# A change to a kernel

A Trainium2 kernel in raw Bass. Each change is traced through the code before it is run; then its result is given, and at the end why.

## The inputs

From the reference program:

~~~python
kernel_name = 'mk_adj_resnorm_d4_adj_r2_419e8f'
~~~

The reference program's inputs, by name, type and shape:

~~~text
x: float32 [64, 128, 256]
adj: float32 [64, 128, 128]
nodemask: bool [64, 128]
L0_gnn_W_qkv: float32 [256, 1536]
L0_gnn_W_out: float32 [512, 256]
L0_gnn_b_out: float32 [256]
L1_gnn_W1: float32 [512, 256]
L1_gnn_b1: float32 [512]
L1_gnn_gamma: float32 [512]
L1_gnn_beta: float32 [512]
L1_gnn_W2: float32 [256, 512]
L1_gnn_b2: float32 [256]
L2_gnn_Wv: float32 [256, 256]
L2_gnn_bv: float32 [256]
L2_gnn_aw: float32 [512, 1]
L2_gnn_ab: float32 [1]
L2_gnn_Wk: float32 [3, 256, 256]
L2_gnn_bk: float32 [3, 256]
L3_gnn_W: float32 [256, 512]
~~~

## The kernel

This version passes the check below. Parts that the changes do not touch are left out, as marked.

~~~python
from contextlib import ExitStack
import concourse.bass as bass
from concourse import mybir
F32 = mybir.dt.float32
F32R = mybir.dt.float32r
BF16 = mybir.dt.bfloat16
U8 = mybir.dt.uint8
ALU = mybir.AluOpType
ACT = mybir.ActivationFunctionType
AX_X = mybir.AxisListType.X
AX_XY = mybir.AxisListType.XY
P = 128
# ... lines 13 to 21 left out
def gnn_stack_kernel(nc, x, adj, nodemask, W_qkv, W_out, b_out, W1, b1, gamma, beta, W2, b2,
                     Wv, bv, aw, ab, Wk, bk, W3, out):
    NG, N, D = x.shape
    G = 2
    ITERS = NG // G
    DC = D // P
    INNER = HEADS * DH
# ... lines 29 to 31 left out
    QKB = 2 * INNER // P
    SCALE = float(DH) ** -0.5
    VX = DH + 1
    assert N == P and D == 256 and DHID == 512 and INNER == 512 and QKB == 8
    ctx = ExitStack()
    with ctx:
# ... lines 38 to 40 left out
        place = [arena_base]
        def at(name, shape, dt=F32, keep=True):
            size = 1
            for n in shape[1:]:
                size *= n
            size *= {F32: 4, F32R: 4, BF16: 2, U8: 1}[dt]
            t = nc.alloc_sbuf_tensor_at(name, shape, dt, offset=place[0])
            place[0] += (size + 31) // 32 * 32
            assert place[0] <= arena_base + free - 32, (name, place[0])
            return t
        def pair(name, shape):
            return at(name + "_hi", shape, F32R), at(name + "_lo", shape, F32R)
        ident = at("ident", [P, P])
        wqk = pair("wqk", [P, DC, 2, HEADS, DH])
        wvo = pair("wvo", [P, DC, INNER + D])
        wout = pair("wout", [P, IC, D])
        w1t = pair("w1t", [P, DC, DHID])
        w2t = pair("w2t", [P, HC, D])
        wk01 = pair("wk01", [P, DC, 2, D])
        wk2 = pair("wk2", [P, DC, D + 2])
        wi = pair("wi", [P, DC, P])
        w3t = pair("w3t", [P, DC, 2, D])
        bout_bc = at("bout_bc", [P, D])
        b1_bc = at("b1_bc", [P, DHID])
        b2_bc = at("b2_bc", [P, D])
        bk_bc = at("bk_bc", [P, D])
        bw_bc = at("bw_bc", [P, D])
        mask33 = at("mask33", [P, NG])
        gate_c = at("gate_c", [P, 1])
        mask_ab = at("mask_ab", [P, 4])
        mhalf = at("mhalf", [P, 1])
        eps_c = at("eps_c", [P, 1])
        vext = at("vext", [P, G, HEADS, VX])
        z2 = pair("z2", [P, G, D + 2])
        wone = at("wone", [P, G, 2])
        mrow_l = at("mrow_l", [P, G, P], BF16)
        mrow_r = at("mrow_r", [P, G, P], BF16)
        xin = at("xin", [P, G, D])
# ... lines 79 to 85 stand in the diff
        aT = pair("aT", [P, G, P])
        HT = at("HT", [P, G, P])
        BHT = at("BHT", [P, G, P])
        DHn = at("DHn", [P, G, P])
# ... lines 90 to 98 stand in the diff
        osb = at("osb", [P, HEADS, DH])
        oT = pair("oT", [P, G, IC, P])
        ys0 = at("ys0", [P, G, D])
        ysb = at("ysb", [P, G, D])
        x1 = at("x1", [P, G, D])
        x2 = at("x2", [P, G, D])
        x3 = at("x3", [P, G, D])
        xout = at("xout", [P, G, D])
        resid = at("resid", [P, G, D])
        x1_twice = at("x1_twice", [P, G, D])
        axT = pair("axT", [P, G, DC, P])
        hid = at("hid", [P, G, DHID])
        hT = pair("hT", [P, G, HC, P])
        z01 = at("z01", [P, G, 2, D])
        e1 = at("e1", [P, G, P])
        e2 = at("e2", [P, G, P])
        al = at("al", [P, G, P])
        alT = pair("alT", [P, G, P])
        yv = at("yv", [P, G, D])
        yT = pair("yT", [P, G, D])
        za = at("za", [P, G, D])
        zb = pair("zb", [P, G, D])
        m33 = at("m33", [P, G])
        cnt = at("cnt", [P, G])
        Be = at("Be", [P, G])
        degf = at("degf", [P, G])
        degb = at("degb", [P, G])
        dcol = at("dcol", [P, G, 2])
        dpos = at("dpos", [P, G])
        dsafe = at("dsafe", [P, G])
        drec = at("drec", [P, G])
        Dn = at("Dn", [P, G])
        rA = at("rA", [P, G])
        m8 = at("m8", [P, G, HEADS])
        rl = at("rl", [P, G, 2, HEADS // 2])
        sj = at("sj", [P, G, 2])
        den = at("den", [P, G])
        rden = at("rden", [P, G])
        NORM0, NORMH, NORM1, NORM2, NORM3 = range(5)
# ... lines 138 to 144 stand in the diff
        wout_raw = at("wout_raw", [P, IC, D])
        w1_raw = at("w1_raw", [P, HC, D])
        w2_raw = at("w2_raw", [P, DC, DHID])
        w3_raw = at("w3_raw", [P, DC, 2 * D])
        wk_raw = at("wk_raw", [P, 3, DC, D])
        wv2_raw = at("wv2_raw", [P, DC, D])
        aw_bc = at("aw_bc", [P, 2, D])
        bv_bc = at("bv_bc", [P, D])
        ab_bc = at("ab_bc", [P, 1])
        bk_raw = at("bk_raw", [P, 3, D])
        gamma_c = at("gamma_c", [P, HC])
        beta_c = at("beta_c", [P, HC])
        beta_bc = at("beta_bc", [P, HC, P])
        wvT = at("wvT", [P, IC, D])
        w2T_raw = at("w2T_raw", [P, HC, D])
        prod = at("prod", [P, 2, DC, D])
        wji = at("wji", [P, 2, DC])
        bprod = at("bprod", [P, 2, D])
# ... lines 163 to 169 stand in the diff
            return ctx.enter_context(nc.semaphore(name))
        ld_wqkv, ld_wout, ld_w1, ld_w2, ld_w3, ld_wk, ld_wv, ld_gate, ld_vec, ld_mask, ld_gb = (
            sem(n) for n in ("ld_wqkv", "ld_wout", "ld_w1", "ld_w2", "ld_w3", "ld_wk", "ld_wv", "ld_gate",
                             "ld_vec", "ld_mask", "ld_gb"))
        ident_ok = sem("ident_ok")
        pool_const = sem("pool_const")
        set_flat = sem("set_flat")
        set_maskf = sem("set_maskf")
        set_beta = sem("set_beta")
        set_prod = sem("set_prod")
        set_wji = sem("set_wji")
        set_pe = sem("set_pe")
        set_copy = sem("set_copy")
        set_hi = sem("set_hi")
        set_lo = sem("set_lo")
        set_small = sem("set_small")
        x_in, a_in, m_in, y_out = (sem(n) for n in ("x_in", "a_in", "m_in", "y_out"))
        (pe_adjT, pe_xT0, pe_qk, pe_D, pe_v, pe_vo, pe_DHT, pe_AT, pe_S, pe_PT, pe_PV, pe_OT, pe_y0) = (
            sem("pe_" + n) for n in ("adjT", "xT0", "qk", "D", "v", "vo", "DHT", "AT", "S", "PT", "PV", "OT", "y0"))
        (act_adjT, act_xT0, act_gate, act_qk, act_v, act_vo, act_DHT, act_AT, act_exp, act_PT, act_OT,
         act_gT, act_adjTb, act_mrow, act_mbc) = (
            sem("act_" + n) for n in ("adjT", "xT0", "gate", "qk", "v", "vo", "DHT", "AT", "exp", "PT", "OT",
                                        "gT", "adjTb", "mrow", "mbc"))
        (dve_xT0, dve_HT, dve_wone, dve_m33, dve_Be, dve_Dn, dve_DH, dve_vo, dve_sub, dve_O, dve_OT, dve_y0, dve_mv0,
         dve_deg, dve_x1) = (sem("dve_" + n) for n in ("xT0", "HT", "wone", "m33", "Be", "Dn", "DH", "vo", "sub", "O", "OT", "y0",
                                                "mv0", "deg", "x1"))
        (pool_resid0, pool_BHT, pool_gate, pool_gT, pool_rs0) = (
            sem("pool_" + n) for n in ("resid0", "BHT", "gate", "gT", "rs0"))
        (pe_ax, pe_h, pe_hT, pe_y1, pe_xT2, pe_Z01, pe_Z2, pe_si, pe_T1, pe_T2, pe_xT3, pe_Z3, pe_T3) = (
            sem("pe_" + n) for n in ("ax", "h", "hT", "y1", "xT2", "Z01", "Z2", "si", "T1", "T2", "xT3", "Z3", "T3"))
        (act_ax, act_relu, act_hT, act_xT2, act_Z01, act_Z2, act_E, act_Y, act_xT3, act_za, act_zb,
         act_u, act_aT, act_x1, act_al) = (
            sem("act_" + n) for n in ("ax", "relu", "hT", "xT2", "Z01", "Z2", "E", "Y", "xT3", "za", "zb", "u",
                                        "aT", "x1", "al"))
        (dve_ax, dve_hb, dve_mvh, dve_hT, dve_mv1, dve_xT2, dve_Z2, dve_sj, dve_al, dve_Y, dve_Yl, dve_o2,
         dve_mv2, dve_xT3, dve_zb, dve_o3, dve_mv3, dve_hn, dve_x2, dve_x3,
         dve_alw) = (
            sem("dve_" + n) for n in ("ax", "hb", "mvh", "hT", "mv1", "xT2", "Z2", "sj", "al", "Y", "Yl", "o2",
                                      "mv2", "xT3", "zb", "o3", "mv3", "hn", "x2", "x3",
                                      "alw"))
        (pool_resid1, pool_rsh, pool_rs1, pool_rs2, pool_aT, pool_z0, pool_Yl, pool_out) = (
            sem("pool_" + n) for n in ("resid1", "rsh", "rs1", "rs2", "aT", "z0", "Yl", "out"))
        dve_fstep, dve_bstep, pool_fstep, pool_bstep = (
            sem(n) for n in ("dve_fstep", "dve_bstep", "pool_fstep", "pool_bstep"))
        DVE_FSTEPS, DVE_BSTEPS, POOL_FSTEPS, POOL_BSTEPS = 7 + 3 * G, 4 + 9 * G, 1 + G, 2 + 4 * G
        class Steps:
            def __init__(self, eng, counter, i, per_group):
                self.eng, self.counter, self.i, self.per_group, self.n = eng, counter, i, per_group, 0
# ... lines 218 to 221 left out
            def wait(self, n):
                self.eng.wait_ge(self.counter, self.i * self.per_group + n)
# ... lines 224 to 233 left out
        SET_WVT, SET_W2T, SET_W1, SET_W3, SET_WVO, SET_BW, SET_MASK = 1, 2, 3, 4, 5, 6, 7
        FIRST_FROM_PSUM = len(splits)
        for c in range(DC):
            splits.append((PS[:, 2 + c, :], w1t[0][:, c], w1t[1][:, c], None, (set_pe, SET_W1)))
        for c in range(DC):
            splits.append((PS[:, 4 + c, :].rearrange("p (t o) -> p t o", t=2), w3t[0][:, c], w3t[1][:, c], None,
                           (set_pe, SET_W3)))
        FIRST_FROM_SBUF = len(splits)
        splits.append((wout_raw[:], wout[0][:], wout[1][:], None, (ld_wout, 16)))
        for k in range(2):
            splits.append((wk_raw[:, k], wk01[0][:, :, k, :], wk01[1][:, :, k, :], None, (ld_wk, 48)))
        splits.append((wk_raw[:, 2], wk2[0][:, :, 0:D], wk2[1][:, :, 0:D], None, (ld_wk, 48)))
        FIRST_DERIVED = len(splits)
        splits.append((PS[:, bQ, :].rearrange("p (c d) -> p c d", c=DC), wvo[0][:, :, INNER:], wvo[1][:, :, INNER:],
                       None, (set_pe, SET_WVO)))
        for k in range(HC):
            splits.append((w2T_raw[:, k], w2t[0][:, k], w2t[1][:, k], gamma_c[:, k:k + 1], (set_copy, 2)))
        splits.append((wji[:, 0, :], wk2[0][:, :, D], wk2[1][:, :, D], None, (set_wji, 1)))
        for c in range(DC):
            splits.append((wji[:, 1, c:c + 1].to_broadcast([P, P]), wi[0][:, c, :], wi[1][:, c, :], None,
                           (set_wji, 1)))
        N_SPLITS = len(splits)
        N_COPIES = 4
        N_SMALL = 3
        xg = x.rearrange("g n d -> n g d")
        ag = adj.rearrange("g n m -> n g m")
        og = out.rearrange("g n d -> n g d")
        mask_rows = nodemask.rearrange("(i g) n -> i (g n)", g=G)
        def set_up_done(eng):
            eng.wait_ge(set_hi, N_SPLITS)
            eng.wait_ge(set_lo, N_SPLITS)
            eng.wait_ge(set_copy, N_COPIES)
            eng.wait_ge(set_small, N_SMALL)
            eng.wait_ge(pool_const, 13)
            eng.wait_ge(ld_vec, 16 * 3)
        dve_past, pool_past = sem("dve_past"), sem("pool_past")
        def settle(eng):
            eng.sem_inc(dve_past if eng is nc.vector else pool_past, 1)
        block = ctx.enter_context(nc.Block())
        @block.sync
        def _(sp):
            sp.dma_start(wqkv_raw[:].rearrange("p c h t d -> p c (h t d)"),
                         W_qkv.rearrange("(c p) n -> p c n", p=P)).then_inc(ld_wqkv, 16)
# ... lines 277 to 282 stand in the diff
            sp.dma_start(bk_raw[:], bk.partition_broadcast(P)).then_inc(ld_gate, 16)
# ... lines 284 to 294 stand in the diff
                sp.wait_ge(dve_deg, i + 1)
                sp.wait_ge(dve_DH, i * G + G)
                sp.wait_ge(pool_resid0, i + 1)
                sp.wait_ge(act_mbc, i + 1)
                sp.wait_ge(act_mrow, i * 2 + 2)
# ... lines 300 to 306 stand in the diff
                used(j + 1)
                load_group(j + 2)
                store_group(j)
            store_group(ITERS - 2)
            store_group(ITERS - 1)
            sp.wait_ge(y_out, 16 * ITERS)
        @block.tensor
        def _(pe):
            def mm3(dst, lhs, rhs, start=True, stop=True):
                pe.matmul(dst, lhs[0], rhs[0], start=start, stop=False)
                pe.matmul(dst, lhs[0], rhs[1], start=False, stop=False)
                return pe.matmul(dst, lhs[1], rhs[0], start=False, stop=stop)
            def both(t, *index):
                return t[0][index], t[1][index]
            A = slice(None)
            def set_up():
                pe.wait_ge(ident_ok, 2)
                pe.wait_ge(set_flat, 1)
                for k in range(IC):
                    for c in range(DC):
                        last = pe.transpose(PS[:, bA + k // 2, (k % 2) * D + c * P:(k % 2) * D + (c + 1) * P],
                                            wv_flat[:, c, k * P:(k + 1) * P], ident[:])
                last.then_inc(set_pe, 1)
                pe.wait_ge(ld_w2, 16)
                for k in range(HC):
                    for c in range(DC):
                        last = pe.transpose(PS[:, bQ + k // 2, (k % 2) * D + c * P:(k % 2) * D + (c + 1) * P],
                                            w2_raw[:, c, k * P:(k + 1) * P], ident[:])
                last.then_inc(set_pe, 1)
                pe.wait_ge(ld_w1, 16)
                for c in range(DC):
                    for k in range(HC):
                        last = pe.transpose(PS[:, 2 + c, k * P:(k + 1) * P], w1_raw[:, k, c * P:(c + 1) * P], ident[:])
                last.then_inc(set_pe, 1)
                pe.wait_ge(ld_w3, 16)
                for c in range(DC):
                    for t in range(2):
                        for o in range(DC):
                            last = pe.transpose(PS[:, 4 + c, t * D + o * P:t * D + (o + 1) * P],
# ... lines 346 to 351 stand in the diff
                        last = pe.matmul(PS[:, bQ, c * D:(c + 1) * D], wvT[:, k, c * P:(c + 1) * P], wout_raw[:, k, :],
                                         start=(k == 0), stop=(k == IC - 1))
                last.then_inc(set_pe, 1)
                pe.wait_ge(set_beta, 1)
                for k in range(HC):
                    last = pe.matmul(PS[:, bR, 0:D], beta_bc[:, k, :], w2T_raw[:, k, :],
# ... lines 358 to 364 stand in the diff
                    pe.wait_ge(dve_o2, j * G + 1)
                for g in range(G):
                    last = pe.transpose(PS[:, bA, g * P:(g + 1) * P], adj_in[:, g, :], ident[:])
                last.then_inc(pe_adjT, 1)
            def xT0_(i):
                pe.wait_ge(x_in, i * 16 + 16)
                pe.wait_ge(dve_O, i * G)
                for c in range(DC):
                    for g in range(G):
                        last = pe.transpose(PS[:, bE, (c * G + g) * P:(c * G + g + 1) * P],
                                            xin[:, g, c * P:(c + 1) * P], ident[:])
                last.then_inc(pe_xT0, 1)
            def qk_(i, k):
                bank = (bC, bD)[k % 2]
                if k == 0:
                    pe.wait_ge(act_xT0, i + 1)
                    pe.wait_ge(dve_xT0, i + 1)
# ... lines 382 to 386 left out
                for m in range(2 * k, 2 * k + 2):
                    t, h = m // 4, 2 * (m % 4)
                    for c in range(DC):
                        last = mm3(PS[:, bank, (m % 2) * G * P:(m % 2 + 1) * G * P],
                                   both(wqk, A, c, t, slice(h, h + 2)), both(xT0, A, c),
                                   start=(c == 0), stop=(c == DC - 1))
                last.then_inc(pe_qk, 1)
            def D_(i):
# ... lines 395 to 398 left out
                for g in range(G):
                    last = pe.matmul(PS[:, bA, 2 * g:2 * g + 2], HT[:, g, :], wone[:, g, :], start=True, stop=True)
                last.then_inc(pe_D, 1)
            def v_(i, g):
                bv_, bo_ = ((bB, bD), (bE, bC))[g]
                for c in range(DC):
                    last = mm3(PS[:, bv_, :], both(xT0, A, c, g), both(wvo, A, c, slice(0, INNER)),
# ... lines 406 to 408 left out
                for c in range(DC):
                    last = mm3(PS[:, bo_, 0:D], both(xT0, A, c, g), both(wvo, A, c, slice(INNER, INNER + D)),
                               start=(c == 0), stop=(c == DC - 1))
                last.then_inc(pe_vo, 1)
            def DHT_(i):
                pe.wait_ge(dve_DH, i * G + G)
                for g in range(G):
                    last = pe.transpose(PS[:, bA, g * P:(g + 1) * P], DHn[:, g, :], ident[:])
                last.then_inc(pe_DHT, 1)
            def AT_(i):
                pe.wait_ge(act_DHT, i + 1)
                pe.wait_ge(pool_BHT, i * G + G)
                for g in range(G):
                    last = pe.matmul(PS[:, bA, g * P:(g + 1) * P], BHT[:, g, :], DHT[:, g, :], start=True, stop=True)
                last.then_inc(pe_AT, 1)
            def S_(i, t):
# ... lines 425 to 429 left out
                banks = ((bB, bD), (bC, bE))[t]
# ... lines 431 to 435 left out
                for k in range(HEADS // 2):
                    for par in range(2):
                        p = par * DH
                        last = pe.matmul(PS[:, banks[par], k * P:(k + 1) * P], qk[p:p + DH, k, t, :],
                                         qk[p:p + DH, QKB // 2 + k, t, :], start=False,
                                         stop=(k == HEADS // 2 - 1), skip_group_check=True)
                last.then_inc(pe_S, 1)
            def PT_(i, t):
                pe.wait_ge(act_exp, i * G + t + 1)
                for h in range(HEADS):
                    last = pe.transpose(PS[:, (bB, bD)[h // 4], (h % 4) * P:(h % 4 + 1) * P], prob[:, t, h, :],
                                        ident[:])
# ... lines 448 to 458 left out
            def OT_(i, t, j):
# ... lines 460 to 462 left out
                for k in range(IC):
                    last = pe.transpose(PS[:, bP, k * P:(k + 1) * P], osb[:, 2 * k:2 * k + 2, :], ident[:])
                last.then_inc(pe_OT, 1)
            def W_(i, t):
# ... lines 467 to 470 left out
                dst = PS[:, (bB, bD)[t], 0:D]
# ... lines 472 to 474 left out
            def ax_(j, g, n):
# ... lines 476 to 479 left out
                for c in range(DC):
                    last = pe.matmul(PS[:, (bP, bA)[g], c * P:(c + 1) * P], x1[:, g, c * P:(c + 1) * P], AT[:, g, :],
# ... lines 482 to 505 left out
            def xT2_(j):
                pe.wait_ge(dve_x2, j * G + G)
                for c in range(DC):
                    for g in range(G):
                        last = pe.transpose(PS[:, bR, (c * G + g) * P:(c * G + g + 1) * P],
                                            x2[:, g, c * P:(c + 1) * P], ident[:])
                last.then_inc(pe_xT2, 1)
            def xT3_(j, g):
                pe.wait_ge(dve_x3, j * G + g + 1)
                for c in range(DC):
                    last = pe.transpose(PS[:, (bQ, bR)[g], c * P:(c + 1) * P], x3[:, g, c * P:(c + 1) * P], ident[:])
                last.then_inc(pe_xT3, 1)
            def Z_(j, g, i):
# ... lines 519 to 527 left out
                for c in range(DC):
                    last = mm3(PS[:, (bQ, bA)[g], 0:D + 2], both(xT2, A, c, g), both(wk2, A, c),
# ... lines 530 to 542 left out
            def T2_(j, g):
                pe.wait_ge(act_Y, j * G + g + 1)
                pe.wait_ge((dve_Yl, pool_Yl)[g], j + 1)
                mm3(PS[:, (bA, bQ)[g], 0:D], both(alT, A, g), both(yT, A, g)).then_inc(pe_T2, 1)
            def Z3_(j, g):
                pe.wait_ge(act_xT3, j * G + g + 1)
                pe.wait_ge(dve_xT3, j * G + g + 1)
                for c in range(DC):
                    last = mm3(PS[:, (bP, bA)[g], :], both(xT2, A, c, g), both(w3t, A, c),
# ... lines 552 to 559 left out
            def group(i, j, n):
# ... lines 561 to 613 left out
                    adjT_(n, j)
                if B:
                    xT3_(j, 0)
                    xT3_(j, 1)
                if L:
                    qk_(n, 0)
                if B:
                    Z3_(j, 0)
                    Z3_(j, 1)
                    T3_(j, 0)
                if F:
                    ax_(i, 0, n)
                if L:
                    qk_(n, 1)
                if B:
                    T3_(j, 1)
                if F:
# ... lines 631 to 637 stand in the diff
                group(j + 1, j, j + 2)
            group(ITERS - 1, ITERS - 2, None)
            group(None, ITERS - 1, None)
        @block.scalar
        def _(act):
            act.dma_start(mask8[:], nodemask).then_inc(ld_mask, 16)
            act.dma_start(beta_c[:], beta.rearrange("(k p) -> p k", p=P), allow_slow_non_contiguous=True).then_inc(ld_gb, 16)
            act.dma_start(gamma_c[:], gamma.rearrange("(k p) -> p k", p=P), allow_slow_non_contiguous=True).then_inc(ld_gb, 16)
            act.dma_start(wv2_raw[:], Wv.rearrange("(c p) n -> p c n", p=P)).then_inc(ld_wv, 16)
            copy = ACT.Copy
            def set_up():
                def move(dst, src, n):
                    act.wait_ge(set_pe, n)
                    act.activation(dst, src, copy).then_inc(set_copy, 1)
                for n, (src, hi, lo, factor, (ready, value)) in enumerate(splits):
# ... lines 653 to 658 stand in the diff
                    else:
# ... lines 660 to 666 stand in the diff
                act.activation(adjT[:].rearrange("p g n -> p (g n)"), PS[:, bA, 0:G * P], copy).then_inc(act_adjT, 1)
            def xT0_(i):
                act.wait_ge(pe_xT0, i + 1)
                act.activation(xT0[0][:].rearrange("p c g n -> p (c g n)"), PS[:, bE, :], copy).then_inc(act_xT0, 1)
            def gate_(i):
                act.wait_ge(act_adjT, i + 1)
                act.wait_ge(pool_gT, i)
                act.activation(gate[:], adjT[:], ACT.Exp, scale=-1.0).then_inc(act_gate, 1)
            def mask_(i):
                act.wait_ge(m_in, i * 16 + 16)
                act.wait_ge(pe_S, i * G)
                act.wait_ge(pool_gate, i)
                for dst, a in ((mrow_l, 0), (mrow_r, 2)):
                    act.activation(dst[:].rearrange("p g n -> p (g n)"), mask_bc8[:], ACT.Identity,
                                   bias=mask_ab[:, a + 1:a + 2], scale=mask_ab[:, a:a + 1]).then_inc(act_mrow, 1)
                act.activation(mbc[:], mask_bc8[:], copy).then_inc(act_mbc, 1)
            def gT_(i):
                act.wait_ge(pool_gate, i + 1)
                act.activation(gT[0][:], gate[:], copy).then_inc(act_gT, 1)
            def carry(i):
                act.wait_ge(dve_al, i * G)
                act.wait_ge(pool_aT, i)
                act.activation(adjTb[:], adjT[:], copy).then_inc(act_adjTb, 1)
            def qk_(i, k):
                act.wait_ge(pe_qk, i * 4 + k + 1)
                act.activation(qk[:, 2 * k:2 * k + 2].rearrange("p m g n -> p (m g n)"),
                               PS[:, (bC, bD)[k % 2], :], copy).then_inc(act_qk, 1)
            def v_(i, g):
                bv_, bo_ = ((bB, bD), (bE, bC))[g]
# ... lines 696 to 701 left out
            def DHT_(i):
                act.wait_ge(pe_DHT, i + 1)
                act.activation(DHT[:].rearrange("p g n -> p (g n)"), PS[:, bA, 0:G * P], copy).then_inc(act_DHT, 1)
            def AT_(i):
                act.wait_ge(pe_AT, i + 1)
                act.activation(AT[:].rearrange("p g n -> p (g n)"), PS[:, bA, 0:G * P], copy).then_inc(act_AT, 1)
# ... lines 708 to 710 left out
            def PT_(i, t):
                act.wait_ge(pe_PT, i * G + t + 1)
                act.activation(probT[:].rearrange("p (b k) n -> p b (k n)", b=2), PS[:, bB:bD + 1, :], copy)\
# ... lines 714 to 727 left out
            def ax_(j, g):
                act.wait_ge(pe_ax, j * G + g + 1)
                act.activation(axT[0][:, g].rearrange("p c n -> p (c n)"), PS[:, (bP, bA)[g], 0:D], copy)\
# ... lines 731 to 749 left out
            def Z2_(j, g):
                act.wait_ge(pe_Z2, j * G + g + 1)
                act.wait_ge(dve_sj, j * G + g + 1)
                act.activation(z2[0][:, g, 0:D], PS[:, (bQ, bA)[g], 0:D], copy).then_inc(act_Z2, 1)
            def E_(j, g):
                act.wait_ge(pe_si, j + 1)
                act.wait_ge(dve_sj, j * G + g + 1)
                src = PS[:, bP, g * P:(g + 1) * P]
                act.activation(e1[:, g], src, ACT.Exp, bias=sj[:, g, 0:1]).then_inc(act_E, 1)
                act.activation(e2[:, g], src, ACT.Exp, bias=sj[:, g, 1:2], scale=SLOPE).then_inc(act_E, 1)
# ... lines 760 to 765 left out
            def Z3_(j, g):
                act.wait_ge(pe_Z3, j * G + g + 1)
                act.activation(zb[0][:, g], PS[:, (bP, bA)[g], D:2 * D], copy).then_inc(act_zb, 1)
                act.activation(za[:, g], PS[:, (bP, bA)[g], 0:D], copy).then_inc(act_za, 1)
            def group(i, j, n):
# ... lines 771 to 823 left out
                    xT0_(n)
                    adjT_(n)
                if B:
                    xT3_(j, 0)
                    xT3_(j, 1)
                if L:
                    qk_(n, 0)
                if B:
                    Z3_(j, 0)
                    Z3_(j, 1)
                if F:
                    x1_(i, 0)
                    ax_(i, 0)
                if L:
                    qk_(n, 1)
                if F:
                    ax_(i, 1)
# ... lines 841 to 847 stand in the diff
                group(j + 1, j, j + 2)
            group(ITERS - 1, ITERS - 2, None)
            group(None, ITERS - 1, None)
        @block.vector
        def _(dve):
            def f32(t):
                return t.bitcast(F32)
            def set_up():
                dve.wait_ge(ld_wqkv, 16)
                dve.tensor_copy(wv_flat[:].rearrange("p c (h d) -> p c h d", h=HEADS), wqkv_raw[:, :, :, 2, :])\
                    .then_inc(set_flat, 1)
                def rows():
                    dve.wait_ge(ld_mask, 16)
                    dve.tensor_scalar(maskf[:], mask8[:], MIX, None, ALU.mult).then_inc(set_maskf, 1)
                    dve.wait_ge(ld_gb, 32)
                    dve.tensor_copy(beta_bc[:], beta_c[:].unsqueeze(2).to_broadcast([P, HC, P])).then_inc(set_beta, 1)
                def gate_vectors():
                    dve.wait_ge(set_prod, 2)
                    dve.tensor_reduce(wji[:], prod[:], AX_X, ALU.add).then_inc(set_wji, 1)
                    dve.wait_ge(set_prod, 3)
                    dve.tensor_reduce(bsum[:], bprod[:], AX_XY, ALU.add).then_inc(set_small, 1)
                    dve.wait_ge(set_small, 1)
                    dve.tensor_tensor(gate_c[:], bsum[:], ab_bc[:], ALU.add).then_inc(set_small, 1)
                    dve.tensor_reduce(bk_bc[:], bk_raw[:].rearrange("p k d -> p d k"), AX_X, ALU.add).then_inc(set_small, 1)
                for n, (src, hi, lo, factor, (ready, value)) in enumerate(splits):
                    if n == FIRST_FROM_PSUM:
# ... lines 874 to 879 stand in the diff
                    dve.wait_ge(ready, value)
                    if factor is None:
                        dve.tensor_tensor(lo, src, f32(hi), ALU.subtract).then_inc(set_lo, 1)
                    else:
                        dve.scalar_tensor_tensor(lo, src, factor, f32(hi), ALU.mult, ALU.subtract).then_inc(set_lo, 1)
            def low_part(lo, src, hi, hi_ready, value, done):
                dve.wait_ge(hi_ready, value)
                dve.tensor_tensor(lo, src, f32(hi), ALU.subtract).then_inc(done, 1)
            def stats(step, src, n, g, done):
                aggregate(step, step.count(dve.bn_stats(st[:, n, g], src)), n, g, done)
            def aggregate(step, counted, n, g, done):
                step.wait(counted)
                settle(dve)
                dve.bn_aggr(mv[:, n, g], st[:, n, g]).then_inc(done, 1)
            def normalise(dst, src, n, g, scale_ready, value, done):
                dve.wait_ge(scale_ready, value)
                dve.tensor_scalar(dst, src, mv[:, n, g, 0:1], rs[:, n, g, 1:2], ALU.subtract, ALU.mult)\
                    .then_inc(done, 1)
            def front(i):
                step = Steps(dve, dve_fstep, i, DVE_FSTEPS)
                counted = {}
                def xT0_():
                    low_part(xT0[1][:].rearrange("p c g n -> p (c g n)"), PS[:, bE, :],
                             xT0[0][:].rearrange("p c g n -> p (c g n)"), act_xT0, i + 1, dve_xT0)
                def incidence():
                    dve.wait_ge(act_adjT, i + 1)
                    dve.tensor_scalar(HT[:], adjT[:], 0.0, None, ALU.not_equal).then_inc(dve_HT, 1)
                    dve.tensor_copy(wone[:, :, 0:1], adjT[:, :, 0:1]).then_inc(dve_wone, 1)
                    dve.tensor_copy(m33[:], mask33[:, bass.ds(i * G, G)]).then_inc(dve_m33, 1)
                def counts():
# ... lines 910 to 913 left out
                    dve.wait_ge(a_in, i * 16 + 16)
                    dve.tensor_reduce(degf[:], adj_in[:], AX_X, ALU.add).then_inc(dve_deg, 1)
                def Dn_():
                    dve.wait_ge(pe_D, i + 1)
                    step.done(dve.tensor_copy(dcol[:].rearrange("p g t -> p (g t)"), PS[:, bA, 0:2 * G]))
# ... lines 919 to 925 left out
                    for g in range(G):
                        dve.tensor_scalar(DHn[:, g], adj_in[:, g], 0.0, Dn[:, g:g + 1], ALU.not_equal, ALU.mult)\
                            .then_inc(dve_DH, 1)
                def vo_(g):
                    dve.wait_ge(act_vo, i * G + g + 1)
                    dve.scalar_tensor_tensor(vo[1][:, g], PS[:, (bD, bC)[g], 0:D], m33[:, g:g + 1], f32(vo[0][:, g]),
                                             ALU.mult, ALU.subtract).then_inc(dve_vo, 1)
                def scores(t):
                    dve.wait_ge(pe_S, i * G + t + 1)
                    return (PS[:, bB:bD + 1, :], PS[:, bC:bE + 1, :])[t].rearrange("p b (h n) -> p b h n", n=P)
# ... lines 936 to 938 left out
                def sub_(t):
                    s = scores(t)
                    m = m8[:, t].rearrange("p (b h) -> p b h", b=2).unsqueeze(3).to_broadcast([P, 2, HEADS // 2, P])
                    dve.tensor_tensor(prob[:, t].rearrange("p (b h) n -> p b h n", b=2), s, m, ALU.subtract)\
# ... lines 943 to 957 left out
                def y0_(t):
                    dve.wait_ge(pe_y0, i * G + t + 1)
                    dve.wait_ge(pool_resid0, i + 1)
                    dve.tensor_tensor(ys0[:, t], PS[:, (bB, bD)[t], 0:D], ys0[:, t], ALU.add).then_inc(dve_y0, 1)
# ... lines 962 to 969 left out
            def back(j):
                step = Steps(dve, dve_bstep, j, DVE_BSTEPS)
                counted = {}
                def ax_(g):
                    low_part(axT[1][:, g].rearrange("p c n -> p (c n)"), PS[:, (bP, bA)[g], 0:D],
# ... lines 975 to 1000 left out
                def Z_(g):
                    s = PS[:, (bQ, bA)[g], D:D + 1]
# ... lines 1003 to 1005 left out
                def z2_(g):
                    low_part(z2[1][:, g, 0:D], PS[:, (bQ, bA)[g], 0:D], z2[0][:, g, 0:D], act_Z2, j * G + g + 1,
# ... lines 1008 to 1015 left out
                def all_(g):
                    dve.wait_ge(act_al, j * G + g + 1)
                    dve.wait_ge(dve_alw, j * G + g + 1)
                    dve.tensor_tensor(alT[1][:, g], al[:, g], f32(alT[0][:, g]), ALU.subtract).then_inc(dve_al, 1)
# ... lines 1020 to 1031 left out
                def o2_(g):
                    dve.wait_ge(pe_T2, j * G + g + 1)
                    dve.wait_ge(pool_z0, j * G + g + 1)
                    dve.scalar_tensor_tensor(ysb[:, g], PS[:, (bA, bQ)[g], 0:D], rden[:, g:g + 1], z01[:, g, 0],
# ... lines 1036 to 1050 left out
                def zb_(g):
                    dve.wait_ge(act_za, j * G + g + 1)
                    low_part(zb[1][:, g], PS[:, (bP, bA)[g], D:2 * D], zb[0][:, g], act_zb, j * G + g + 1, dve_zb)
# ... lines 1054 to 1062 left out
            def group(i, j, n):
# ... lines 1064 to 1160 left out
                    mv0_(1)
                if B:
                    zb_(0)
                if F:
                    x1_(1)
                if B:
                    zb_(1)
                    o3_(0)
                if F:
                    back(i)[1](0)
                    back(i)[1](1)
                if B:
                    o3_(1)
                if F:
                    assert fstep.n == DVE_FSTEPS, fstep.n
                if B:
# ... lines 1177 to 1183 stand in the diff
                group(j + 1, j, j + 2)
            group(ITERS - 1, ITERS - 2, None)
            group(None, ITERS - 1, None)
        @block.gpsimd
        def _(pool):
            def set_up():
                pool.memset(ident[:], 0.0).then_inc(ident_ok, 1)
                pool.wait_ge(ident_ok, 1)
                pool.affine_select(out=ident[:], in_=ident[:], compare_op=ALU.not_equal, fill=1.0, base=0,
                                   pattern=[[-1, P]], channel_multiplier=1).then_inc(ident_ok, 1)
                pool.dma_start(bout_bc[:], b_out.partition_broadcast(P)).then_inc(ld_vec, 16)
                pool.dma_start(b1_bc[:], b1.partition_broadcast(P)).then_inc(ld_vec, 16)
                pool.dma_start(b2_bc[:], b2.partition_broadcast(P)).then_inc(ld_vec, 16)
                pool.memset(vext[:, :, :, DH:VX], 1.0 / MIX).then_inc(pool_const, 1)
                pool.memset(z2[0][:, :, D:D + 2].bitcast(F32), 1.0).then_inc(pool_const, 1)
                pool.memset(z2[1][:, :, D:D + 2].bitcast(F32), 0.0).then_inc(pool_const, 1)
                pool.memset(wone[:, :, 1:2], 1.0).then_inc(pool_const, 1)
# ... lines 1201 to 1209 left out
                        last = pool.memset(mask_ab[base:base + rows, col:col + 1], second)
                    last.then_inc(pool_const, 1)
                pool.wait_ge(pool_const, 11)
                for base in (0, DH):
                    for col, first in enumerate((BIG, -BIG, 0.0, 1.0)):
                        last = pool.memset(mask_ab[base:base + 1, col:col + 1], first)
                    last.then_inc(pool_const, 1)
                pool.wait_ge(pool_const, 13)
                pool.wait_ge(ld_wv, 16)
                pool.wait_ge(ld_gate, 16 * 4)
                for t in range(2):
                    pool.tensor_tensor(prod[:, t], wv2_raw[:], aw_bc[:, t:t + 1, :].to_broadcast([P, DC, D]), ALU.mult)\
                        .then_inc(set_prod, 1)
                pool.tensor_tensor(bprod[:], aw_bc[:], bv_bc[:].unsqueeze(1).to_broadcast([P, 2, D]), ALU.mult)\
                    .then_inc(set_prod, 1)
                for n, (src, hi, lo, factor, (ready, value)) in enumerate(splits):
                    if FIRST_FROM_SBUF <= n < FIRST_DERIVED:
                        pool.wait_ge(set_hi, n + 1)
                        pool.wait_ge(ready, value)
                        pool.tensor_tensor(lo, src, hi.bitcast(F32), ALU.subtract).then_inc(set_lo, 1)
            def scale(step, n, g, ready, value, graphs=1):
                pool.wait_ge(ready, value)
                gs = slice(g, g + graphs)
                step.done(pool.tensor_tensor(rs[:, n, gs, 0], mv[:, n, gs, 1], eps_c[:].to_broadcast([P, graphs]),
                                             ALU.add))
                return pool.tensor_tensor(rs[:, n, gs, 1], rs[:, n, gs, 0], mhalf[:].to_broadcast([P, graphs]),
                                          ALU.pow)
            def front(i):
                step = Steps(pool, pool_fstep, i, POOL_FSTEPS)
                def operator():
                    pool.wait_ge(dve_Be, i + 1)
                    settle(pool)
                    for g in range(G):
                        pool.tensor_scalar(BHT[:, g], HT[:, g], Be[:, g:g + 1], None, ALU.mult)\
                            .then_inc(pool_BHT, 1)
                def resid_():
                    pool.wait_ge(x_in, i * 16 + 16)
                    pool.tensor_tensor(ys0[:], xin[:], bout_bc[:].unsqueeze(1).to_broadcast([P, G, D]), ALU.add)\
                        .then_inc(pool_resid0, 1)
                def gate_():
# ... lines 1250 to 1252 left out
                    step.done(pool.tensor_tensor(gate[:], gate[:], adjT[:], ALU.add))
                    pool.tensor_tensor(flat, flat, mbc[:], ALU.mult).then_inc(pool_gate, 1)
                def gT_():
                    pool.wait_ge(act_gT, i + 1)
                    pool.tensor_tensor(gT[1][:], gate[:], gT[0][:].bitcast(F32), ALU.subtract).then_inc(pool_gT, 1)
# ... lines 1258 to 1260 left out
            def back(j):
# ... lines 1262 to 1273 left out
                def out_(g):
# ... lines 1275 to 1278 left out
                    pool.tensor_scalar(xout[:, g], ysb[:, g], mv[:, NORM3, g, 0:1], rs[:, NORM3, g, 1:2],
                                       ALU.subtract, ALU.mult).then_inc(pool_out, 1)
                def aT_():
                    pool.wait_ge(act_aT, j + 1)
                    pool.tensor_tensor(aT[1][:], adjTb[:], aT[0][:].bitcast(F32), ALU.subtract).then_inc(pool_aT, 1)
# ... lines 1284 to 1286 left out
                def Yl_():
                    pool.wait_ge(act_Y, j * G + 2)
                    pool.tensor_tensor(yT[1][:, 1], yv[:, 1], yT[0][:, 1].bitcast(F32), ALU.subtract)\
                        .then_inc(pool_Yl, 1)
                return step, resid_, rsh_, rs1_, rs2_, out_, aT_, z0_, Yl_
            def group(i, j, n):
                F, B = i is not None, j is not None
                if F:
                    fstep, operator, fresid_, gate_, gT_, rs0_ = front(i)
                if B:
                    bstep, resid_, rsh_, rs1_, rs2_, out_, aT_, z0_, Yl_ = back(j)
                if B:
                    rsh_(0)
                    rsh_(1)
                    resid_(0)
                    resid_(1)
                if F:
                    operator()
                    gate_()
                if B:
                    rs1_()
                if F:
                    gT_()
                    fresid_()
                if B:
                    aT_()
                    z0_(0)
                    z0_(1)
                    Yl_()
                    rs2_()
                if F:
                    rs0_(0)
                    rs0_(1)
                if B:
                    out_(0)
                    out_(1)
                if F:
                    assert fstep.n == POOL_FSTEPS, fstep.n
                if B:
# ... lines 1326 to 1332 stand in the diff
                group(j + 1, j, j + 2)
            group(ITERS - 1, ITERS - 2, None)
            group(None, ITERS - 1, None)
_INS = ['x', 'adj', 'nodemask', 'L0_gnn_W_qkv', 'L0_gnn_W_out', 'L0_gnn_b_out', 'L1_gnn_W1', 'L1_gnn_b1',
        'L1_gnn_gamma', 'L1_gnn_beta', 'L1_gnn_W2', 'L1_gnn_b2', 'L2_gnn_Wv', 'L2_gnn_bv', 'L2_gnn_aw', 'L2_gnn_ab',
        'L2_gnn_Wk', 'L2_gnn_bk', 'L3_gnn_W']
def kernel(**inputs):
    import numpy as _np
    import concourse.bacc as _bacc
    from concourse import mybir as _mybir
    from concourse.bass_utils import run_bass_kernel_spmd as _run
    nc = _bacc.Bacc("TRN2", target_bir_lowering=False, num_devices=1)
    arrays, args = {}, []
    for name in _INS:
        a = _np.ascontiguousarray(inputs[name])
        if a.dtype == _np.bool_:
            a = a.view(_np.uint8)
# ... lines 1350 to 1356 left out
~~~

## The check

Each version is built for the chip and then run in the instruction-level simulator with its race detector on. The run must end, and the outputs must be finite and agree with the reference within bounds. A version can fail by a data race, a semaphore race, a deadlock, NaN or inf, wrong values, a read of memory that it has not written, or a refusal by the build. The simulator fills memory that was never written with NaN and refuses most reads of bytes that still belong to an earlier tile.

## Change 1, to the kernel above

~~~diff
--- before.py
+++ after.py
@@ -79,7 +79,6 @@
         adj_in = at("adj_in", [P, G, P])
         mask_bc8 = at("mask_bc8", [P, G * P], U8)
         work_base = place[0]
-        adjT = at("adjT", [P, G, P])
         adjTb = at("adjTb", [P, G, P])
         gate = at("gate", [P, G, P])
         gT = pair("gT", [P, G, P])
@@ -90,9 +89,7 @@
         DHT = at("DHT", [P, G, P])
         AT = at("AT", [P, G, P])
         mbc = at("mbc", [P, G * P])
-        xT0 = pair("xT0", [P, DC, G, P])
         xT2 = pair("xT2", [P, DC, G, P])
-        qk = at("qk", [P, QKB, G, P])
         vo = pair("vo", [P, G, D])
         prob = at("prob", [P, 2, HEADS, P])
         probT = at("probT", [P, HEADS, P])
@@ -138,7 +135,10 @@
         st = at("st", [P, 5, G, 6])
         mv = at("mv", [P, 5, G, 2])
         rs = at("rs", [P, 5, G, 2])
-        work_end = place[0]
+        early_base = place[0]
+        adjT = at("adjT", [P, G, P])
+        xT0 = pair("xT0", [P, DC, G, P])
+        qk = at("qk", [P, QKB, G, P])
         place[0] = work_base
         wqkv_raw = at("wqkv_raw", [P, DC, HEADS, 3, DH])
         wv_flat = at("wv_flat", [P, DC, INNER])
@@ -163,7 +163,7 @@
         bsum = at("bsum", [P, 1])
         mask8 = at("mask8", [NG, P], U8)
         maskf = at("maskf", [NG, P])
-        assert place[0] <= work_end
+        assert place[0] <= early_base
         PS = ctx.enter_context(nc.psum_tensor("PS", [P, 8, 512], F32))
         bA, bB, bD, bC, bE, bP, bQ, bR = range(8)
         def sem(name):
@@ -277,6 +277,12 @@
             sp.dma_start(w2_raw[:], W2.rearrange("(c p) n -> p c n", p=P)).then_inc(ld_w2, 16)
             sp.dma_start(w1_raw[:], W1.rearrange("(c p) n -> p c n", p=P)).then_inc(ld_w1, 16)
             sp.dma_start(w3_raw[:], W3.rearrange("(c p) n -> p c n", p=P)).then_inc(ld_w3, 16)
+            def load_group(i):
+                sp.dma_start(adj_in[:], ag[:, bass.ds(i * G, G), :]).then_inc(a_in, 16)
+                sp.dma_start(xin[:], xg[:, bass.ds(i * G, G), :]).then_inc(x_in, 16)
+                sp.dma_start(mask_bc8[:], mask_rows[bass.ds(i, 1), :].rearrange("a n -> (a n)").partition_broadcast(P))\
+                    .then_inc(m_in, 16)
+            load_group(0)
             sp.dma_start(aw_bc[:], aw.rearrange("(t n) a -> t (n a)", t=2).partition_broadcast(P)).then_inc(ld_gate, 16)
             sp.dma_start(bv_bc[:], bv.partition_broadcast(P)).then_inc(ld_gate, 16)
             sp.dma_start(ab_bc[:], ab.partition_broadcast(P)).then_inc(ld_gate, 16)
@@ -284,11 +290,6 @@
             sp.dma_start(wout_raw[:], W_out.rearrange("(c p) n -> p c n", p=P)).then_inc(ld_wout, 16)
             for k in range(3):
                 sp.dma_start(wk_raw[:, k], Wk[k].rearrange("(c p) n -> p c n", p=P)).then_inc(ld_wk, 16)
-            def load_group(i):
-                sp.dma_start(adj_in[:], ag[:, bass.ds(i * G, G), :]).then_inc(a_in, 16)
-                sp.dma_start(xin[:], xg[:, bass.ds(i * G, G), :]).then_inc(x_in, 16)
-                sp.dma_start(mask_bc8[:], mask_rows[bass.ds(i, 1), :].rearrange("a n -> (a n)").partition_broadcast(P))\
-                    .then_inc(m_in, 16)
             def used(i):
                 sp.wait_ge(pe_adjT, i + 1)
                 sp.wait_ge(pe_xT0, i + 1)
@@ -300,7 +301,6 @@
             def store_group(j):
                 sp.wait_ge(pool_out, j * G + G)
                 sp.dma_start(og[:, bass.ds(j * G, G), :], xout[:]).then_inc(y_out, 16)
-            load_group(0)
             used(0)
             load_group(1)
             with sp.Fori(0, ITERS - 2) as j:
@@ -346,6 +346,9 @@
                                                 w3_raw[:, o, t * D + c * P:t * D + (c + 1) * P], ident[:])
                 last.then_inc(set_pe, 1)
                 pe.wait_ge(set_copy, 2)
+                pe.wait_ge(set_hi, FIRST_FROM_SBUF)
+                pe.wait_ge(set_lo, FIRST_FROM_SBUF)
+                group(None, None, 0)
                 pe.wait_ge(ld_wout, 16)
                 for c in range(DC):
                     for k in range(IC):
@@ -358,7 +361,7 @@
                                      start=(k == 0), stop=(k == HC - 1))
                 last.then_inc(set_pe, 1)
                 pe.wait_ge(set_maskf, 1)
-                pe.transpose(PS[:, bA, 0:NG], maskf[:], ident[0:NG, 0:NG]).then_inc(set_pe, 1)
+                pe.transpose(PS[:, bB, 0:NG], maskf[:], ident[0:NG, 0:NG]).then_inc(set_pe, 1)
             def adjT_(i, j):
                 pe.wait_ge(a_in, i * 16 + 16)
                 if j is not None:
@@ -631,7 +634,6 @@
                     ax_(i, 1, n)
             set_up()
             set_up_done(pe)
-            group(None, None, 0)
             group(0, None, 1)
             group(1, 0, 2)
             with pe.Fori(1, ITERS - 2) as j:
@@ -653,6 +655,8 @@
                     if n == FIRST_FROM_PSUM:
                         move(wvT[:].rearrange("p (b k) d -> p b (k d)", b=2), PS[:, bA:bA + 2, :], SET_WVT)
                         move(w2T_raw[:].rearrange("p (b k) d -> p b (k d)", b=2), PS[:, bQ:bQ + 2, :], SET_W2T)
+                    if n == FIRST_DERIVED:
+                        group(None, None, 0)
                     act.wait_ge(ready, value)
                     if factor is None:
                         act.activation(hi, src, copy).then_inc(set_hi, 1)
@@ -660,7 +664,7 @@
                         act.wait_ge(ld_gb, 32)
                         act.activation(hi, src, copy, scale=factor).then_inc(set_hi, 1)
                 move(bw_bc[:], PS[:, bR, 0:D], SET_BW)
-                move(mask33[:], PS[:, bA, 0:NG], SET_MASK)
+                move(mask33[:], PS[:, bB, 0:NG], SET_MASK)
             def adjT_(i):
                 act.wait_ge(pe_adjT, i + 1)
                 act.wait_ge(act_adjTb, i)
@@ -841,7 +845,6 @@
                     x1_(i, 1)
             set_up()
             set_up_done(act)
-            group(None, None, 0)
             group(0, None, 1)
             group(1, 0, 2)
             with act.Fori(1, ITERS - 2) as j:
@@ -874,6 +877,7 @@
                         rows()
                     if n == FIRST_DERIVED:
                         gate_vectors()
+                        group(None, None, 0)
                     if FIRST_FROM_SBUF <= n < FIRST_DERIVED:
                         continue
                     dve.wait_ge(set_hi, n + 1)
@@ -1177,7 +1181,6 @@
                     assert bstep.n == DVE_BSTEPS, bstep.n
             set_up()
             set_up_done(dve)
-            group(None, None, 0)
             group(0, None, 1)
             group(1, 0, 2)
             with dve.Fori(1, ITERS - 2) as j:
@@ -1326,7 +1329,6 @@
                     assert bstep.n == POOL_BSTEPS, bstep.n
             set_up()
             set_up_done(pool)
-            group(None, None, 0)
             group(0, None, 1)
             group(1, 0, 2)
             with pool.Fori(1, ITERS - 2) as j:
~~~

### Trace

1. The hunks in order.
 - Layout: `adjT`, `xT0` and `qk` leave their old places and follow `rs`, after the new `early_base`. The set-up overlay must now end below `early_base`.
 - SP: `load_group(0)` (`a_in`, `x_in`, `m_in`) is issued before the gate vectors.
 - PE: new waits `set_hi` and `set_lo` at `FIRST_FROM_SBUF`, then `group(None, None, 0)` inside set-up. The mask transpose goes to bB instead of bA.
 - ACT: the group runs at `n == FIRST_DERIVED`; `mask33` is read from bB.
 - DVE: the group runs after `gate_vectors()`.
 - PE, ACT, DVE and Pool lose the group after `set_up_done`.

2. Does the overlay still fit? In bytes per partition: wqkv_raw 12288, wv_flat 4096, four raws (wout, w1, w2, w3) 16384, wk_raw 6144, wv2_raw 2048, aw_bc 2048, bv_bc 1024, ab_bc 32, bk_raw 3072, gamma and beta 64, beta_bc 2048, wvT 4096, w2T_raw 4096, prod 4096, wji 32, bprod 2048, bsum 32, mask8 128, maskf 512. The sum is 64288. From `work_base` to `early_base`, the buffers adjTb through probT give about 33792, osb and oT 10240, the eight [P,G,D] buffers 16384 and axT 4096. That is 64512 already, with hid, hT, z01 and more still to come. The assert holds, and the arena total is unchanged because the three tiles only move.

3. Do early writes hit raw weights? ACT writes `adjT`, `xT0[0]`, `qk`, and DVE writes `xT0[1]`; all lie past `early_base`, above the overlay. `adj_in`, `xin` and `mask_bc8` lie below `work_base`. The early load therefore overwrites nothing live. Some lines of the groups are left out, so only these visible accesses are judged.

4. SP order: `load_group(0)` needs no wait, and `used(0)` still precedes `load_group(1)`. Each load semaphore still sees 16 from one DMA before the next load of that stream. This closes.

5. Cycles. PE stops for `set_hi`, which ACT supplies from splits before `FIRST_FROM_SBUF`; those need SET_W1 and SET_W3, already issued by PE. ACT then does the four SBUF splits, which need only `ld_wout` and `ld_wk`, and enters its group. DVE enters after `set_prod` 3, which Pool gives after `ld_gate` 64 and `ld_wv`. Pool waits on nothing from PE's early group. Afterwards PE issues SET_WVO, for which ACT waits only after its own group. No cycle appears.

6. The mask bank. wvT occupied banks 0 and 1 and was drained by ACT before `set_copy` 2, for which PE waits. The mask transpose into bB is ordered after that. The first scores in bB come after PE's `set_up_done`, which needs `set_copy` 4 and so includes the mask33 move. bQ and bR for SET_WVO and SET_BW are likewise drained by `set_copy` 2. The change of bank closes.

7. What do the early PE writes land on? `xT0_` writes bE = bank 4, `qk_` writes bC = 3 and bD = 2. Set-up left w1 transposes in banks 2 and 3 and w3 transposes in banks 4 and 5. Each is read twice: by ACT for the high part and by DVE for `dve.tensor_tensor(lo, src, f32(hi), ALU.subtract).then_inc(set_lo, 1)`. PE must thus know that both readers have finished. The high half is `pe.wait_ge(set_hi, FIRST_FROM_SBUF)`; ACT alone increments `set_hi`, in split order, so that count names the right splits.

8. Does `pe.wait_ge(set_lo, FIRST_FROM_SBUF)` name the right splits? DVE increments it for each n outside the SBUF range. Pool also has `pool.tensor_tensor(lo, src, hi.bitcast(F32), ALU.subtract).then_inc(set_lo, 1)` for `FIRST_FROM_SBUF <= n < FIRST_DERIVED`, which is wout, two of wk01 and wk2: four increments. Write F for `FIRST_FROM_SBUF`. DVE contributes F before it reaches the derived splits, Pool contributes 4, and the wait asks for F.

9. Is Pool held back until DVE has given its F? Pool's first one waits for `set_hi` F+1 and `ld_wout` 16. ACT reaches F+1 without waiting on `set_lo` or on any DVE low part. Pool's earlier waits are `pool_const`, `ld_wv` and `ld_gate`, none from DVE. Nothing printed orders a Pool increment after DVE's low parts.

10. By hand with a slow DVE: DVE has finished only F-4 low parts, none of the four PSUM ones. ACT runs on to `set_hi` F+4, Pool adds its four, and `set_lo` reads F. PE passes, and its transpose into bank 4 can meet DVE's pending read of w3 there; `qk_` in banks 3 and 2 likewise. The Trainium skill's PSUM page says that a TensorE write and a VectorE access on one bank and quadrant at once raise an error, and that nothing arbitrates.

11. Did another wait have this form? `set_up_done` asks for `N_SPLITS`, the total of both contributors, so every increment is needed there. The new wait asks for a partial total of a counter with two unordered producers, which different increments can meet. If DVE happens to be fast, values are right, but the missing order remains for the detector.

12. Removed groups: Pool's `group(None, None, 0)` had neither F nor B, so its printed body issued nothing. The `wone` and `m33` reads belong to front work after `set_up_done`.

13. Weighing. Space, aliasing, cycles and the mask bank close. What stands is the partial wait on `set_lo`, incremented by both DVE and Pool. The ambiguity of the wait comes first, at PE's wait itself, and exists on every schedule. The PSUM overlap on banks 2 to 4 is its consequence and needs a late DVE. The forecast is a report of a semaphore race, with a data race as the lesser alternative.

Verdict before the run: it fails with a semaphore race (chance of passing: 7 in 100).

### Result

The version failed with a semaphore race.

~~~text
SemaphoreRace: Pool (I-3546) increments semaphore 121:set_lo from 8 to 9 and is not ordered after PE (I-302)'s wait for it >= 8, which can be met by DVE (I-2436) (incremented it to 1), DVE (I-2439) (incremented it to 2), DVE (I-2442) (incremented it to 3), DVE (I-2445) (incremented it to 4), DVE (I-2452) (incremented it to 5), DVE (I-2455) (incremented it to 6), DVE (I-2458) (incremented it to 7), DVE (I-2461) (incremented it to 8) and also by DVE (I-2436) (incremented it to 1), DVE (I-2439) (incremented it to 2), DVE (I-2442) (incremented it to 3), DVE (I-2445) (incremented it to 4), DVE (I-2452) (incremented it to 5), DVE (I-2455) (incremented it to 6), DVE (I-2458) (incremented it to 7) and this update: on hardware the wait may pass after either.
~~~

## Trying a fix

Steps 8 to 11 found it. With F = 8, Pool (I-3546) can replace DVE (I-2461), which incremented `set_lo` to 8, in PE (I-302)'s wait. Pool's increments need ordering after DVE's first eight; one Pool wait supplies this and leaves the `N_SPLITS` total intact.

~~~diff
--- before.py
+++ after.py
@@ -1226,4 +1226,5 @@
                 pool.tensor_tensor(bprod[:], aw_bc[:], bv_bc[:].unsqueeze(1).to_broadcast([P, 2, D]), ALU.mult)\
                     .then_inc(set_prod, 1)
+                pool.wait_ge(set_lo, FIRST_FROM_SBUF)
                 for n, (src, hi, lo, factor, (ready, value)) in enumerate(splits):
                     if FIRST_FROM_SBUF <= n < FIRST_DERIVED:
~~~

Before Pool's wait passes, only DVE can raise `set_lo`, so all Pool increments follow the eight that PE counts. DVE's ninth follows them in its own order. The new risk is a cycle, but DVE reaches eight before `gate_vectors()`, and Pool has issued all `set_prod` increments before waiting. Totals and space stay the same. The main doubt is a left-out access in the early group that this race hid. Chance of passing: 85 in 100.

The patched version passed the check.

The pass confirms that holding Pool behind DVE's first eight low parts removes the report, and that the new wait closes no cycle; no second fault appeared. The patched version was not run on a chip. This is a cure: `set_lo` at 8 now means DVE alone. It gives up the overlap of Pool's four low parts with DVE's first eight and keeps every line of the change. Apart from PE's wait and Pool's new one, no printed wait asks for a partial total of `set_lo`.

## Why change 1 failed

The rule that decides is visible in the message: an increment that a wait did not count but that can replace one it counted is safe only when ordered after that wait or after the increments it counted. Before the change the printed waits on `set_lo` asked only for `N_SPLITS`, the total of both producers, and the early group came after them.

A chip could be harmed: if at least two of the 8 are Pool's, DVE may still have to read the w3 transposes in bank 4 (its seventh low part) when `xT0_` writes there. The Trainium skill's PSUM page says that such an overlap raises `PSUM_COLLISION` and is not arbitrated.

The trace in hindsight. Steps 8, 9 and 11 decided it and hold, except that the list of Pool's waits in step 9 leaves out its wait on its own `ident_ok`, which brings no order from DVE. Step 2 is wrong in "about 33792" and "64512 already": the tiles adjTb through probT give 32768 and the running sum is 63488, below 64288 until `hid` adds 4096, so its conclusion on the fit still holds. Step 10 is wrong in "`qk_` in banks 3 and 2 likewise", and step 13 in "banks 2 to 4": `qk_` first waits for `dve_xT0`, which DVE gives after its 8 low parts, so only bank 4 is exposed. The result settles F as 8. Steps 3, 5 and 12 rest partly on left-out group lines; the patched version's pass shows no fault there.

To carry over. When work moves ahead of a full set-up barrier behind a partial count, list every engine that increments that semaphore. If a second producer can increment it before the counted increments are complete, and so replace one of them, the count does not name the increments it is meant to prove.
